# A change to a kernel

A Trainium2 kernel in raw Bass. Each change is traced through the code before it is run; then its result is given, and at the end why.

## The inputs

From the reference program:

~~~python
kernel_name = 'mk_recurrent_d1_jaxref_r8_78caa7'
~~~

The reference program's inputs, by name, type and shape:

~~~text
L0_attn_hidden_states: float32 [2, 1024, 512]
L0_attn_in_proj_w: float32 [10304, 512]
L0_attn_conv_weight: float32 [6144, 4]
L0_attn_conv_bias: float32 [6144]
L0_attn_dt_bias: float32 [64]
L0_attn_A_log: float32 [64]
L0_attn_D: float32 [64]
L0_attn_norm_weight: float32 [4096]
L0_attn_out_proj_w: float32 [512, 4096]
L0_ffn_lora_A: float32 [8, 16, 512]
L0_ffn_lora_B: float32 [8, 512, 16]
L0_ffn_W: float32 [512, 512]
L0_ffn_bias: float32 [512]
L0_ffn_lora_weights: float32 [8]
~~~

## The kernel

This version passes the check below. Parts that the changes do not touch are left out, as marked.

~~~python
from contextlib import ExitStack
import concourse.bass as bass
from concourse import mybir
F32 = mybir.dt.float32
F32R = mybir.dt.float32r
# ... lines 6 to 11 stand in the diff
GC = INNER // GROUPS
GH = HEADS // GROUPS
CONV = INNER + 2 * GROUPS * NS
# ... lines 15 to 20 stand in the diff
NBLK = SEQ // BLK
LORA_N, LORA_R = 8, 16
# ... lines 23 to 26 left out
NB = GROUPS * NBLK * BATCH
N = NB * CPB
TOK = BATCH * NCH
DRAIN = 2
CONV_AT, GATE_AT = 14, 20
NORM_AHEAD = 4
# ... lines 33 to 40 stand in the diff
        self.engine, self.passed = engine, {}
    def wait_ge(self, sem, n):
        if n > self.passed.get(sem.name, 0):
            self.passed[sem.name] = n
            self.engine.wait_ge(sem, n)
def batch(i):
    return i // (NCH * GROUPS)
def group(i):
    return i // NCH
def inner(i):
    return (NCH - 1) * (i // NCH) + min(i % NCH, NCH - 2) + 1
# ... lines 52 to 55 left out
def linear_at(s):
    return s - 4 if 0 <= s - 4 < TOK else None
# ... lines 58 to 64 stand in the diff
    nb, r = i // CPB + 1, i % CPB
    return nb * MT + 2 * r - 1 if r and nb < NB else None
def conv_late(i):
    nb, r = i // CPB + 1, i % CPB
    return nb * MT + 2 * r if r < CPB - 1 and nb < NB else None
def taps_done(k):
    return (TAPS - 1) * (k + 1)
def tile_of(k):
    nb, at = divmod(k, MT)
# ... lines 74 to 87 left out
def heads_bc(ap, n=HD):
    return ap.unsqueeze(2).to_broadcast([P, GH, n])
def by_head(ap):
    return ap.rearrange("p (h c) -> p h c", h=GH)
def build(nc, hidden, w_in_t, conv_w, conv_b, dt_bias, a_log, d_skip, norm_w, w_out_t,
          lora_a, lora_b_t, w_ffn_t, ffn_bias, lora_w, out):
    ctx = ExitStack()
    with ctx:
        def sb(name, shape, dt=F32):
            return ctx.enter_context(nc.sbuf_tensor(name, shape, dt))
        def sem(name):
            return ctx.enter_context(nc.semaphore("s_" + name))
        decays_d = nc.dram_tensor("decays_d", [BATCH, NCH, HEADS, P], F32).ap()
        totals_d = nc.dram_tensor("totals_d", [BATCH, NCH, HEADS], F32).ap()
        prefix_d = nc.dram_tensor("prefix_d", [P, NCH, P], F32).ap()
# ... lines 103 to 108 stand in the diff
        stats = sb("stats", [P, 2, 6])
        xn_hi = sb("xn_hi", [P, KT, SEQ], F32R)
        xn_lo = sb("xn_lo", [P, KT, SEQ], F32R)
        out_sum = sb("out_sum", [P, NCH, DM])
        wconv_hi = sb("wconv_hi", [P, KT, MT * P], F32R)
        wconv_lo = sb("wconv_lo", [P, KT, MT * P], F32R)
        wgate_hi = sb("wgate_hi", [P, KT, GC], F32R)
        wgate_lo = sb("wgate_lo", [P, KT, GC], F32R)
        wout_hi = sb("wout_hi", [P, XT, DM], F32R)
        wout_lo = sb("wout_lo", [P, XT, DM], F32R)
        stage = [sb(f"stage{i}", [P, KT * GC]) for i in range(2)]
        xc = [sb(f"xc{i}", [P, MT, BLK]) for i in range(2)]
        decay = [sb(f"decay{i}", [P, GH * P]) for i in range(3)]
# ... lines 122 to 128 stand in the diff
        cpre = [sb(f"cpre{i}", [P, GH, P]) for i in range(2)]
        ynt_hi = sb("ynt_hi", [P, XT, P], F32R)
        ynt_lo = sb("ynt_lo", [P, XT, P], F32R)
        state = [sb(f"state{i}", [NS, GC]) for i in range(2)]
# ... lines 133 to 135 left out
        x_again = sb("x_again", [P, DM])
        eye8 = sb("eye8", [P, GH, P])
# ... lines 138 to 144 stand in the diff
        dtb_sb = sb("dtb_sb", [P, 1])
        nega_sb = sb("nega_sb", [P, 1])
        loraw_sb = sb("loraw_sb", [P, 1])
        rstd = sb("rstd", [P, NCH])
        mean_square = sb("mean_square", [P, 2])
        rstd_col = sb("rstd_col", [P, 2])
        half = sb("half", [P, 1])
        eps = sb("eps", [P, 1])
        eye = eye8[:, 0, :]
# ... lines 154 to 156 left out
        turned_x, ps_g = bank("turned_x"), bank("ps_g")
        ps_gate, ps_out, ps_y, ps_s = bank("ps_gate"), bank("ps_out"), bank("ps_y"), bank("ps_s")
        turned = [turned_x, ps_g]
        S = {name: sem(name) for name in """
            lora_par par eye loraw lora_b stat mv var half rstd norm turn_x hi lo
            wffn landed_ffn landed_dt mm_ffn ffn_wl ffn_wh ffn_lo biased ffn_copy ffn_act landed_bias ffn_st0 ffn_st1 ffn_st2 ffn_st3
            nega mm_dt z absz e u negc lnu ru cru dt da dexp zero estart dstart pfx mm_pt pt
            st_decays10 st_decays11 st_decays00 st_decays01 st_totals10 st_totals11 st_totals00 st_totals01
            st_prefix0 st_prefix1 landed_totals0 landed_totals1
            landed_stage0 landed_stage1 scaled hi_dt lo_dt hi_cx lo_cx hi_cbc lo_cbc hi_gate lo_gate
            hi_out lo_out
# ... lines 168 to 177 stand in the diff
        landed_decay = [S["landed_decay0"], S["landed_decay1"], S["landed_decay2"]]
        landed_ahead = [S["landed_ahead0"], S["landed_ahead1"], S["landed_ahead2"]]
# ... lines 180 to 210 left out
        def decay_room(i):
            if i in AHEAD:
                at = AHEAD.index(i)
                return stage[1][:, GH * P:] if at == 0 else stage[0][:, (at - 1) * GH * P:at * GH * P]
            return decay[i % 3][:, :]
        def last_room(i):
            return last[AHEAD.index(i)] if i in AHEAD else last[0]
        def decays_landed(i):
            return (landed_ahead[AHEAD.index(i)], 16) if i in AHEAD else (landed_decay[i % 3], 16 * (i // 3 + 1))
        def lasts(i):
            return (S["last_ahead"], AHEAD.index(i)) if i in AHEAD else (S["last"], inner(i))
# ... lines 222 to 230 left out
            return (ps_conv[0], ps_conv[1], ps_y, ps_gate)[t]
        def turns(ps):
# ... lines 233 to 238 stand in the diff
        BEHIND_FFN = ((0, 6), (1, 0))
        def rate_rooms(q):
            b, j = RATES[q]
# ... lines 242 to 253 left out
        def _(e):
# ... lines 255 to 266 left out
            def rate_totals(q):
                b, j = RATES[q]
                first = j * CPB
# ... lines 270 to 289 left out
            def fetch_conv_x(g):
                at = 0 if g == 0 else 1
# ... lines 292 to 302 left out
            def fetch_gate(g):
# ... lines 304 to 309 left out
                e.dma_start(staged(0, GC), in_cols(g % GROUPS * GC, GC)).then_inc(landed_stage[0], 16)
# ... lines 311 to 315 left out
            def fetch_decays(i):
                b, c = batch(i), i % NCH
                if i == AHEAD[0]:
                    w.wait_ge(S["hi_cx"], KT * BATCH * GROUPS)
                    w.wait_ge(S["lo_cx"], KT * BATCH * GROUPS)
                    w.wait_ge(S["hi_cbc"], KT * BATCH * GROUPS)
                    w.wait_ge(S["lo_cbc"], KT * BATCH * GROUPS)
                elif i in AHEAD:
                    w.wait_ge(S["hi_out"], XT * BATCH * GROUPS)
                    w.wait_ge(S["lo_out"], XT * BATCH * GROUPS)
                else:
                    w.wait_ge(S["mm_in"], i - 2)
# ... lines 328 to 332 left out
                g = group(i) % GROUPS
                e.dma_start(decay_room(i), decays_d[b, c, g * GH:(g + 1) * GH, :].rearrange(
                    "h i -> (h i)").partition_broadcast(P)).then_inc(decays_landed(i)[0], 16)
            def fetch_rows(i):
                b, c, k, g = batch(i), i % NCH, later(i) - 1, group(i) % GROUPS
                w.wait_ge(S["mm_in"], i - 1)
                w.wait_ge(st_rows[b, c // CPB], 16)
# ... lines 340 to 345 stand in the diff
                w.wait_ge(st_xn[c % CPB], 32 if c >= CPB else 0)
                for part, xn in enumerate((xn_hi, xn_lo)):
                    e.dma_start(xn_d[part, c], xn[:, :, chunk_cols(c)].bitcast(F32)).then_inc(st_xn[c % CPB], 16)
            def fetch_normed(c):
                w.wait_ge(S["mm_gate"], N // 2 - NCH + (c // CPB + 1) * CPB)
                w.wait_ge(S["mm_conv"], (NB // 2 - NBLK + 1 + c // CPB) * MT)
# ... lines 352 to 354 left out
            def reload_prefix(i):
                c = i - TURN
                w.wait_ge(S["dtx"], i)
                w.wait_ge(S["last"], inner(i - 1))
                w.wait_ge(S["sdec"], decayed(i - 2))
                w.wait_ge(st_prefix[c // CPB], 16)
                e.dma_start(prefix_dt[:, c, :], prefix_d[:, c, :]).then_inc(landed_prefix[c], 16)
                w.wait_ge(st_totals[1, c // CPB], 16)
                e.dma_start(total_bc[:, c * HEADS:(c + 1) * HEADS],
                            totals_d[1, c].partition_broadcast(P)).then_inc(landed_prefix[c], 16)
            def fetch_last(f):
# ... lines 366 to 370 left out
                elif apart(f):
                    w.wait_ge(S["hi_cx"], KT * BATCH * GROUPS)
                    w.wait_ge(S["lo_cx"], KT * BATCH * GROUPS)
                    w.wait_ge(S["hi_cbc"], KT * BATCH * GROUPS)
                    w.wait_ge(S["lo_cbc"], KT * BATCH * GROUPS)
# ... lines 376 to 403 left out
            for s in range(STEPS):
# ... lines 405 to 407 left out
                if t is not None:
                    b, c = token(t)
                    w.wait_ge(S["biased"], t + 1)
# ... lines 411 to 419 left out
                if s == 20:
# ... lines 421 to 426 stand in the diff
                left = BATCH * GROUPS - 1 - g
# ... lines 428 to 434 left out
                if 0 <= i - TURN < NCH:
                    reload_prefix(i)
                    blk, r = divmod(i - TURN, CPB)
                    for c in ((0, 1), (2,), (3,), ())[r]:
# ... lines 439 to 444 stand in the diff
                    store(finished(i - 1))
                if f is not None and f <= NCH:
                    fetch_last(f)
                if i < N and left:
                    if at == 2:
                        fetch_gate(g + 1)
                    if at == 3:
                        fetch_conv_bc(g + 1)
                    if at == 5 and left > 1:
# ... lines 454 to 459 stand in the diff
                w.wait_ge(st_decays[b, j], 16)
                w.wait_ge(st_totals[b, j], 16)
# ... lines 462 to 467 stand in the diff
        def _(e):
            w = Waits(e)
            def split_hi(hi, raw, tiles, done):
                for t in tiles:
                    e.activation(hi[:, t, :], raw[:, t, :], ACT.Copy).then_inc(done, 1)
            def split_gate(g, tiles):
                w.wait_ge(landed_stage[0], 32 + 32 * g)
                for t in tiles:
                    w.wait_ge(S["mm_gate"], NCH * g - CPB + t + 1 if g > 0 else 0)
                    e.activation(wgate_hi[:, :, chunk_cols(t)], staged(0, GC)[:, :, chunk_cols(t)],
                                 ACT.Copy).then_inc(S["hi_gate"], 1)
            def split_conv_x(g, tiles):
                if g == 0:
                    w.wait_ge(landed_stage[0], 16)
                else:
                    w.wait_ge(landed_stage[1], 48 * g)
                    w.wait_ge(S["mm_conv"], (2 * g - 1) * MT + XT)
                split_hi(wconv_hi[:, :, 0:GC], staged(0 if g == 0 else 1, GC), tiles, S["hi_cx"])
            def split_conv_bc(g, tiles):
                w.wait_ge(landed_stage[1], 32 + 48 * g)
                if g > 0:
                    w.wait_ge(S["mm_conv"], 2 * g * MT)
                split_hi(wconv_hi[:, :, GC:], staged(1, 2 * NS), tiles, S["hi_cbc"])
            def conv(k):
                nb, m, blk, tile = tile_of(k)
# ... lines 493 to 495 left out
                if blk == 0:
                    w.wait_ge(S["edge_sum"], (TAPS - 1) * (nb // NBLK))
                    e.activation(tails[:, m, :], ps[:, BLK - TAPS + 1:], ACT.Copy).then_inc(S["tail"], 1)
# ... lines 499 to 507 left out
                first = 0
                if blk:
                    first = TAPS - 1
# ... lines 511 to 513 left out
                e.activation(acc[:, first:], ps[:, first:], ACT.Identity, bias=convb_sb[:, tile, 0:1],
                             scale=tap).then_inc(S["tap0"], 1)
            def silu(k):
                nb, m, blk, tile = tile_of(k)
                w.wait_ge(S["taps"], taps_done(k))
                e.activation(xc[nb % 2][:, m, :], xc[nb % 2][:, m, :], ACT.Silu).then_inc(S["silu"], 1)
            def rate(q, part):
                b, j = RATES[q]
                zs, es, us, ds = rate_rooms(q)
                if part == 0:
# ... lines 524 to 530 left out
                    e.activation(zs, ps_out[:, :], ACT.Identity,
                                 bias=dtb_sb[:, 0:1]).then_inc(S["z"], 1)
# ... lines 533 to 574 left out
            for s in range(STEPS):
# ... lines 576 to 592 left out
                if t is not None:
                    w.wait_ge(S["mm_ffn"], KT + t + 1)
                    w.wait_ge(S["biased"], t - 1)
                    e.activation(ffn_room[t % 2][:, :], (ps_y if t % 2 == 0 else ps_gate)[:, :],
                                 ACT.Copy).then_inc(S["ffn_copy"], 1)
# ... lines 598 to 613 left out
                if s < GATE_AT:
                    for q, n in rate_part(s):
                        rate(q, part_of(q, n))
            steps = prefix_dt[:, :, :].rearrange("p c i -> p (c i)")
            for i in range(N + DRAIN):
                m, u = i - 1, i - DRAIN
                g, at = divmod(i, NCH)
# ... lines 621 to 626 stand in the diff
                    w.wait_ge(S["scaled"], XT * (g + 1))
# ... lines 628 to 655 stand in the diff
                    if m == 0:
                        w.wait_ge(S["mm_pt"], 2)
# ... lines 658 to 672 stand in the diff
                    w.wait_ge(S["yg"], m + 1)
                    w.wait_ge(S["mm_out"], m)
                    w.wait_ge(S["mm_dt"], len(RATES))
                    e.activation(ynt_hi[:, :, :], turns(y_bank(m)), ACT.Copy).then_inc(S["hi2"], 1)
                for k in gated(i):
                    gate_silu(k)
                if i < N:
                    if at == 3 and left:
# ... lines 681 to 683 left out
                    if at == 0:
                        w.wait_ge(landed_stage[0], 48 + 32 * g)
                        w.wait_ge(S["par"], 128)
                        for t in range(XT):
                            tile = g % GROUPS * XT + t
                            e.activation(staged(0, DM)[:, t, :], staged(0, DM)[:, t, :], ACT.Copy,
                                         scale=normw_sb[:, tile:tile + 1]).then_inc(S["scaled"], 1)
# ... lines 691 to 702 left out
        def _(e):
# ... lines 704 to 713 left out
            def norm_apply(t):
# ... lines 715 to 717 left out
                e.tensor_scalar(buf, buf, mean_var[:, c, 0:1], rstd[:, c:c + 1], ALU.subtract,
                                ALU.mult).then_inc(S["norm"], 1)
            def norm_lo(t):
# ... lines 721 to 727 left out
                e.tensor_tensor(xn_lo[:, :, cols], turns(ps), xn_hi[:, :, cols].bitcast(F32),
                                ALU.subtract).then_inc(S["lo"], 1)
            def taps(k):
                nb, m, blk, tile = tile_of(k)
                ps, acc = ps_conv[k % 2], xc[nb % 2][:, m, :]
                w.wait_ge(S["tap0"], k + 1)
                for d in range(1, TAPS):
# ... lines 735 to 740 stand in the diff
                heads = slice(0, HEADS)
                def starts(buf):
                    return buf.rearrange("p (c i) -> p c i", i=P)[heads, :, 0:1]
                if part == 1:
# ... lines 745 to 747 left out
                    e.scalar_tensor_tensor(es, zs, -1.0, zs, ALU.mult, ALU.min).then_inc(S["absz"], 1)
# ... lines 749 to 753 left out
                elif part == 3:
                    w.wait_ge(S["ru"], q + 1)
                    e.tensor_tensor(es, es, us, ALU.mult).then_inc(S["cru"], 1)
# ... lines 757 to 763 left out
                    e.tensor_scalar(us, ds, nega_sb[:, 0:1], EXP_ZERO, ALU.mult, ALU.max).then_inc(S["da"], 1)
# ... lines 765 to 775 left out
            for s in range(STEPS):
# ... lines 777 to 788 left out
                if s == 1:
                    w.wait_ge(S["lora_par"], 16)
                    e.tensor_scalar(loraw_sb[:, :], loraw_sb[:, :], LORA_SCALE, None, ALU.mult).then_inc(S["loraw"], 1)
                    w.wait_ge(S["wffn"], 32)
                    w.wait_ge(S["loraw"], 1)
                    e.tensor_scalar(lora_bs_sb, lora_b_sb, loraw_sb[:, 0:1], None, ALU.mult).then_inc(S["lora_b"], 1)
# ... lines 795 to 806 left out
                if s == 6:
                    w.wait_ge(S["nega"], 2)
                    e.tensor_scalar(nega_sb[:, :], nega_sb[:, :], -1.0, None, ALU.mult).then_inc(S["nega"], 1)
# ... lines 810 to 812 left out
                if CONV_AT < s <= CONV_AT + MT:
                    taps(s - 1 - CONV_AT)
# ... lines 815 to 820 stand in the diff
                w.wait_ge(S["osum"], sums)
                w.wait_ge(S["ffn_act"], f + 1)
                e.tensor_tensor(acc, acc, factor, ALU.mult).then_inc(S["fin1"], 1)
# ... lines 824 to 831 left out
            def fin_rest(u, f):
# ... lines 833 to 836 left out
                e.tensor_tensor(ps_out[:, :], ps_out[:, :], factor, ALU.mult).then_inc(S["fin1"], 1)
# ... lines 838 to 840 left out
            def step_sizes(i):
                g = group(i) % GROUPS
                return prefix_dt[:, i % NCH, HEADS + g * GH:HEADS + (g + 1) * GH]
            def scan(i):
                d = decay_room(i)
                w.wait_ge(*decays_landed(i))
                w.wait_ge(S["eye"], 2)
                e.tensor_tensor_scan(d, d, eye8[:, :, :].rearrange("p h i -> p (h i)"), 0.0,
                                     ALU.mult, ALU.add).then_inc(scanned(i)[0], 1)
                if i % NCH < NCH - 1:
                    w.wait_ge(*scanned(i))
# ... lines 852 to 866 stand in the diff
                    w.wait_ge(S["last"], inner(TAIL))
                e.tensor_tensor(by_head(d), by_head(d), ps_g[:, P:2 * P].unsqueeze(1).to_broadcast([P, GH, P]),
                                ALU.mult).then_inc(S["M"], 1)
            for i in range(N + DRAIN):
                m, u = i - 1, i - DRAIN
                cm = m % NCH
# ... lines 873 to 898 stand in the diff
                    e.tensor_tensor(y_bank(m)[:, :], y_bank(m)[:, :], skip[:, :], ALU.add).then_inc(S["y"], 1)
                if 0 <= m < N and cm < NCH - 1:
                    new = state[(group(m) + cm) % 2]
                    w.wait_ge(S["mm_u"], inner(m))
                    w.wait_ge(S["sdec"], decayed(m - 1) if m > 0 else 0)
                    if cm > 0:
                        e.tensor_tensor(new[:, :], ps_s[:, :], new[:, :], ALU.add).then_inc(S["state"], 1)
                    else:
                        w.wait_ge(S["mm_in"], m - 1)
                        e.tensor_copy(new[:, :], ps_s[:, :]).then_inc(S["state"], 1)
                if 0 <= m < N:
                    w.wait_ge(S["square"], m + 1)
                    w.wait_ge(S["sgate"], m // CPB * CPB + CPB)
                    e.tensor_tensor(turns(y_bank(m)), turns(y_bank(m)), gate_of(m), ALU.mult).then_inc(S["yg"], 1)
                if TAIL < i < N:
                    mixing_matrix(i)
                if u >= 0:
                    acc, scale = out_sum[:, u % NCH, :], rstd_col[:, u % 2:u % 2 + 1]
                    if u < N - 1:
                        w.wait_ge(S["mm_out"], u + 1)
                        w.wait_ge(S["rstd2"], u + 1)
                    if group(u) % GROUPS == 0:
                        if batch(u) > 0:
                            w.wait_ge(S["stored"], 16 * (u % NCH + 1))
                        e.tensor_scalar(acc, ps_out[:, :], scale, None, ALU.mult).then_inc(S["osum"], 1)
                    elif u == N - 1:
# ... lines 925 to 927 left out
                        w.wait_ge(S["rstd2"], u + 1)
# ... lines 929 to 957 left out
        def _(e):
# ... lines 959 to 1018 left out
            for s in range(STEPS):
# ... lines 1020 to 1034 left out
                if t is not None:
# ... lines 1036 to 1038 left out
                    e.tensor_tensor(ffn_out[t % CPB], ffn_room[t % 2][:, :], bias_sb, ALU.add).then_inc(S["biased"], 1)
# ... lines 1040 to 1045 left out
            def left_of_state(i):
                k = later(i) - 1
                w.wait_ge(landed_rows[k % 2], 16 * (k // 2 + 1))
                w.wait_ge(S["silu"], conv_no(i // CPB, XT + 1) + 1)
# ... lines 1050 to 1055 stand in the diff
                if u >= 0:
                    col = slice(u % 2, u % 2 + 1)
                    w.wait_ge(S["var2"], u + 1)
                    w.wait_ge(S["osum"], u - 1)
                    e.tensor_tensor(rstd_col[:, col], mean_square[:, col], half[:, :], ALU.pow).then_inc(S["rstd2"], 1)
                if i < N:
                    g, at = divmod(i, NCH)
                    left = BATCH * GROUPS - 1 - g
                    if at == 1:
                        if g == 0:
                            w.wait_ge(S["last"], inner(i))
                        split_out(g, range(XT))
                    if at == 3 and left:
                        split_conv_x(g + 1, range(KT))
                    if at == 4 and left:
                        split_gate(g + 1, (0, 1))
                    if at == 5 and left:
# ... lines 1073 to 1078 stand in the diff
                    bm, cm, gm = batch(m), m % NCH, group(m) % GROUPS
                    w.wait_ge(S["square"], m + 1)
                    e.tensor_tensor(square[:, 0:2 * P], square[:, 0:2 * P], square[:, 2 * P:], ALU.add).then_inc(S["sum1"], 1)
                    w.wait_ge(S["sum1"], m + 1)
                    w.wait_ge(S["mm_ssq"], m)
                    e.tensor_tensor(square_sum[:, :], square[:, 0:P], square[:, P:2 * P], ALU.add).then_inc(S["sum2"], 1)
                    if cm < NCH - 2:
                        new, dec = state[(group(m) + cm) % 2], state[(group(m) + cm + 1) % 2]
                        w.wait_ge(S["state"], inner(m))
                        if bm == 0:
                            w.wait_ge(S["pt"], 3 + (cm + 1) // CPB)
                            w.wait_ge(landed_totals[(cm + 1) // CPB], 16)
                        else:
                            w.wait_ge(landed_prefix[cm + 1], 32)
                        w.wait_ge(S["mm_in"], m + 1 if cm > 0 else m)
                        w.wait_ge(S["sdec"], decayed(m - 1) if m > 0 else 0)
                        first = (cm + 1) * HEADS + gm * GH
                        e.tensor_tensor(by_head(dec[:, :]), by_head(new[:, :]), heads_bc(total_bc[:, first:first + GH]),
                                        ALU.mult).then_inc(S["sdec"], 1)
                if i < N:
                    nb, gi = i // CPB, group(i) % GROUPS
                    w.wait_ge(S["silu"], max(conv_no(nb, t) for t in range(XT)) + 1)
                    w.wait_ge(S["par"], 128)
                    w.wait_ge(S["y"], i)
                    w.wait_ge(S["biased"], TOK)
                    e.tensor_tensor(turns(skip), xc[nb % 2][:, 0:XT, block_cols(i % NCH)],
                                    dskip_sb[:, gi * XT:(gi + 1) * XT].unsqueeze(2).to_broadcast([P, XT, P]),
                                    ALU.mult).then_inc(S["skip"], 1)
# ... lines 1107 to 1112 left out
        def _(e):
# ... lines 1114 to 1145 left out
            def conv(k):
                nb, m, blk, tile = tile_of(k)
# ... lines 1148 to 1158 left out
                def xn_lo_ready():
                    w.wait_ge(S["lo"], ready)
# ... lines 1161 to 1163 left out
            def rate(q, part):
                b, j = RATES[q]
                if part == 0:
# ... lines 1167 to 1170 left out
                    passes(ps_out[:, :], (lambda t: dt_hi[:, t, :], lambda t: dt_lo[:, t, :]),
                           xn_cols(slice(j * BLK, (j + 1) * BLK)), KT,
                           lambda: w.wait_ge(S["lo_dt"], KT), lambda: w.wait_ge(S["lo"], ready), S["mm_dt"])
                elif part == 5:
                    ds = rate_rooms(q)[3]
                    w.wait_ge(S["pfx"], q + 1)
                    w.wait_ge(S["pt"], q)
                    for i in range(CPB - 1):
                        e.transpose(ps_s[:, i * P:(i + 1) * P], ds[:, i * P:(i + 1) * P], eye)
                    e.transpose(ps_s[:, (CPB - 1) * P:], ds[:, (CPB - 1) * P:], eye).then_inc(S["mm_pt"], 1)
            def gate(k):
                t, blk, group_no = k % XT, k // XT % NBLK, k // NCH
                w.wait_ge(S["ffn_copy"], TOK if k > 0 else TOK - 1)
                w.wait_ge(S["sgate"], k if k > CPB else k - 1)
                w.wait_ge(S["hi_gate"], XT * group_no + t + 1)
                w.wait_ge(S["hi"], TOK if k >= XT else NCH + CPB)
                w.wait_ge(S["lo"], TOK if k >= XT else NCH + CPB)
                if k >= N // 2:
                    w.wait_ge(landed_xn[blk], 32 * CPB)
# ... lines 1190 to 1204 stand in the diff
                    w.wait_ge(S["wffn"], 32)
                    lora((0, 1))
                if 1 <= s <= TOK:
# ... lines 1208 to 1210 left out
                for q, n in rate_part(s):
                    if part_of(q, n) in (0, 5) and s < GATE_AT and (q, n) not in BEHIND_FFN:
# ... lines 1213 to 1217 left out
                if t is not None:
# ... lines 1219 to 1222 left out
                    passes((ps_y if t % 2 == 0 else ps_gate)[:, :], xn_cols(chunk_cols(c)),
                           weights(wout_hi, wout_lo, slice(0, DM)), KT,
                           lambda: w.wait_ge(S["lo"], t + 1), lambda: w.wait_ge(S["ffn_lo"], KT), S["mm_ffn"])
                for q, n in rate_part(s):
                    if (q, n) in BEHIND_FFN:
# ... lines 1228 to 1235 stand in the diff
                w.wait_ge(S["eye"], 3)
                w.wait_ge(S["sum2"], u + 1)
                w.wait_ge(S["M"], min(u + DRAIN, N))
                halves(ps_g[:, 2 * P:2 * P + 1], square_sum[:, :], ones[:, :]).then_inc(S["mm_ssq"], 1)
# ... lines 1240 to 1243 left out
            def output(u):
                gu = group(u)
                w.wait_ge(S["z"], len(RATES))
# ... lines 1247 to 1255 left out
            for i in range(N + DRAIN):
                m, u = i - 1, i - DRAIN
                xb, cc = xc[i // CPB % 2], block_cols(i % NCH)
# ... lines 1259 to 1261 left out
                if 0 <= m < N:
                    mx, dx = decay_room(m), dtx[m % 2]
                    w.wait_ge(S["M"], m + 1)
                    w.wait_ge(S["sgate"], CPB - 1)
                    w.wait_ge(S["dtx"], m + 1)
                    w.wait_ge(S["lo2"], m if m < TAIL else m - 1)
                    if m >= TAIL:
                        w.wait_ge(S["sgate"], N)
                    if cm > 0:
                        w.wait_ge(S["state"], inner(m - 1))
                        w.wait_ge(S["cpre"], later(m))
                        before, c_left = state[(gm + cm - 1) % 2], cpre[(later(m) - 1) % 2]
                    for two in range(0, GH, 2):
                        for h in (two, two + 1):
                            y_h = y_bank(m)[h % 2 * HD:(h % 2 + 1) * HD, h // 2 * P:(h // 2 + 1) * P]
                            mixed = e.matmul(y_h, dx[:, h * HD:(h + 1) * HD], mx[:, h * P:(h + 1) * P], start=True,
                                             stop=cm == 0, skip_group_check=True)
                        if cm > 0:
                            for h in (two, two + 1):
                                y_h = y_bank(m)[h % 2 * HD:(h % 2 + 1) * HD, h // 2 * P:(h // 2 + 1) * P]
                                mixed = e.matmul(y_h, before[:, h * HD:(h + 1) * HD], c_left[:, h, :], start=False,
                                                 stop=True, skip_group_check=True)
                    mixed.then_inc(S["mm_in"], 1)
# ... lines 1285 to 1302 stand in the diff
                    conv(conv_early(i))
                for k in gated(i):
                    gate(k)
                late_first = i < N and conv_early(i) is None and conv_late(i) is not None
# ... lines 1307 to 1321 stand in the diff
    import numpy as np
    import concourse.bacc as bacc
    from concourse.bass_utils import run_bass_kernel_spmd
    lay = np.ascontiguousarray
    def by_group(a):
        x, bc = a[:INNER // P].reshape(GROUPS, XT, P, -1), a[INNER // P:].reshape(2, GROUPS, P, -1).swapaxes(0, 1)
        return lay(np.concatenate([x, bc], axis=1).transpose(2, 0, 1, 3).reshape(P, CONV // P, -1))
    arrays = {
# ... lines 1330 to 1335 left out
        "d_skip": lay(np.repeat(np.asarray(L0_attn_D), HD).reshape(INNER // P, P).T),
# ... lines 1337 to 1340 left out
        "w_ffn_t": lay(np.asarray(L0_ffn_W).T),
# ... lines 1342 to 1348 stand in the diff
    build(nc, *args, out)
    r = run_bass_kernel_spmd(nc, [arrays], core_ids=[0])
    return r.results[0]["out"]
~~~

## The check

Each version is built for the chip and then run in the instruction-level simulator with its race detector on. The run must end, and the outputs must be finite and agree with the reference within bounds. A version can fail by a data race, a semaphore race, a deadlock, NaN or inf, wrong values, a read of memory that it has not written, or a refusal by the build. The simulator fills memory that was never written with NaN and refuses most reads of bytes that still belong to an earlier tile.

## Change 1, to the kernel above

~~~diff
--- before.py
+++ after.py
@@ -6,6 +6,7 @@
 ALU = mybir.AluOpType
 ACT = mybir.ActivationFunctionType
 P = 128
+SQ = 32
 BATCH, SEQ, DM = 2, 1024, 512
 HEADS, HD, NS, GROUPS, TAPS = 64, 64, 128, 8, 4
 INNER = HEADS * HD
@@ -15,6 +16,8 @@
 KT = DM // P
 XT = GC // P
 MT = XT + 2
+TT = XT + 1
+QUADS = P // SQ
 BLK = 512
 NCH = SEQ // P
 CPB = BLK // P
@@ -33,8 +36,6 @@
 STEPS = GATE_AT + CPB + 2
 TURN = N // 2 - NCH + 1
 TAIL = N - CPB
-SCALED_DTX = N - 8
-SCALED_XW = N - 8
 AHEAD = (N - 1, N - 3, N - 2)
 class Waits:
     def __init__(self, engine):
@@ -58,7 +59,7 @@
 def decayed(i):
     return (NCH - 2) * (i // NCH) + min(i % NCH, NCH - 3) + 1
 def tile_order(nb):
-    return (1, 0, 3, 2, 5, 4) if nb == NB // 2 else tuple(range(MT))
+    return (1, 0, 3, 2, 4, 5) if nb == NB // 2 else tuple(range(MT))
 def conv_no(nb, m):
     return nb * MT + tile_order(nb).index(m)
 def conv_early(i):
@@ -103,6 +104,7 @@
         rows_d = nc.dram_tensor("rows_d", [BATCH, NCH, HEADS, P], F32).ap()
         ffn_d = nc.dram_tensor("ffn_d", [BATCH, NCH, P, DM], F32).ap()
         xn_d = nc.dram_tensor("xn_d", [2, NCH, P, KT, P], F32).ap()
+        turned_d = nc.dram_tensor("turned_d", [2, P, QUADS, TT * SQ], F32).ap()
         normw_sb = sb("normw_sb", [P, INNER // P])
         dskip_sb = sb("dskip_sb", [P, INNER // P])
         mean_var = sb("mean_var", [P, NCH, 2])
@@ -122,7 +124,9 @@
         dtx = [sb(f"dtx{i}", [P, GC]) for i in range(2)]
         skip = sb("skip", [P, GC])
         xw = sb("xw", [P, GC])
-        b_tok = sb("b_tok", [P, NS])
+        squares = sb("squares", [P, QUADS, TT, SQ])
+        x_tok = [sb(f"x_tok{i}", [P, QUADS, XT, SQ]) for i in range(2)]
+        b_tok = [sb(f"b_tok{i}", [P, NS]) for i in range(2)]
         square = sb("square", [P, GC])
         square_sum = sb("square_sum", [P, P])
         sgate = sb("sgate", [P, CPB, CPB, P])
@@ -138,7 +142,7 @@
         tails = sb("tails", [P, MT, TAPS - 1])
         edge = sb("edge", [P, MT, TAPS - 1])
         edge_in = sb("edge_in", [P, MT, TAPS - 1])
-        last = [sb(f"last{i}", [P, GH, 1]) for i in range(3)]
+        last = [sb(f"last{i}", [P, GH, 2]) for i in range(3)]
         ones = sb("ones", [P, 1])
         convw_sb = sb("convw_sb", [P, CONV // P, TAPS])
         convb_sb = sb("convb_sb", [P, CONV // P, 1])
@@ -168,10 +172,11 @@
             mm_conv tap0 tail edge_in edge_sum taps silu
             landed_decay0 landed_decay1 landed_decay2 landed_ahead0 landed_ahead1 landed_ahead2 scan_ahead last_ahead
             landed_rows0 landed_rows1 st_rows10 st_rows11 st_rows00 st_rows01
-            mm_t dtx scan last xw mm_bt b_tok mm_g M skip cpre mm_gate sgate mm_in mm_u
+            turned st_turned landed_tok0 landed_tok1 dtx scan last xw mm_g M skip cpre mm_gate sgate mm_in mm_u
             y state sdec square sum1 sum2 mm_ssq var2 rstd2 yg hi2 lo2 mm_out osum
             landed_io landed_io_apart st_xn0 st_xn1 st_xn2 st_xn3 landed_xn0 landed_xn1 fin1 fin2 last_out stored
             """.split()}
+        landed_tok = [S["landed_tok0"], S["landed_tok1"]]
         landed_x = [sem(f"landed_x{c}") for c in range(NCH)]
         landed_prefix = [sem(f"landed_prefix{c}") for c in range(NCH)]
         landed_stage = [S["landed_stage0"], S["landed_stage1"]]
@@ -233,6 +238,10 @@
             return ps[:, :].rearrange("p (t c) -> p t c", t=KT)
         def chunk_cols(c):
             return slice(c * P, (c + 1) * P)
+        def head_of(tokens, h):
+            return tokens[:, h % 2 * 2:h % 2 * 2 + 2, h // 2, :]
+        def x_of(tokens):
+            return tokens[:, :, :, :].rearrange("p a t i -> p t a i")
         def block_cols(c):
             return chunk_cols(c % CPB)
         RATES = [(1, 0), (1, 1), (0, 0), (0, 1)]
@@ -340,6 +349,23 @@
                 e.dma_start(cpre[k % 2][:, :, :].rearrange("p h i -> p (h i)"),
                             rows_d[b, c, g * GH:(g + 1) * GH, :].rearrange("h i -> (h i)").partition_broadcast(P)
                             ).then_inc(landed_rows[k % 2], 16)
+            def store_turned(i):
+                w.wait_ge(S["turned"], i + 1)
+                w.wait_ge(landed_tok[i % 2], 32 * (i // 2))
+                for a in range(QUADS):
+                    e.dma_start(turned_d[i % 2, :, a, :].rearrange("(b j) c -> j b c", j=SQ),
+                                squares[a * SQ:(a + 1) * SQ, :, :, :].rearrange("j b t i -> j b (t i)")
+                                ).then_inc(S["st_turned"], 16)
+            def fetch_tokens(i):
+                w.wait_ge(S["st_turned"], 16 * QUADS * (i + 1))
+                if i >= 2:
+                    w.wait_ge(S["dtx"], i - 1)
+                    w.wait_ge(S["xw"], inner(i - 2))
+                    w.wait_ge(S["mm_u"], inner(i - 2))
+                e.dma_start(x_tok[i % 2][:, :, :, :].rearrange("p a t i -> p a (t i)"),
+                            turned_d[i % 2, :, :, 0:P]).then_inc(landed_tok[i % 2], 16)
+                e.dma_start(b_tok[i % 2][:, :].rearrange("p (a i) -> p a i", i=SQ),
+                            turned_d[i % 2, :, :, P:P + SQ]).then_inc(landed_tok[i % 2], 16)
             def keep_normed(c):
                 w.wait_ge(S["hi"], c + 1)
                 w.wait_ge(S["lo"], c + 1)
@@ -421,6 +447,9 @@
                     fetch_decays(0)
                 if s == 22:
                     fetch_out(0)
+                if s == 23:
+                    store_turned(0)
+                    fetch_tokens(0)
             for i in range(N + DRAIN):
                 f = finished(i)
                 g, at = divmod(i, NCH)
@@ -439,6 +468,8 @@
                         fetch_normed(blk * CPB + c)
                 if i + 1 < N and (i + 1) % NCH:
                     fetch_rows(i + 1)
+                if i + 1 < N:
+                    store_turned(i + 1)
                 if f is not None and f > NCH:
                     fetch_last(f)
                 if i > 0 and finished(i - 1) is not None:
@@ -454,6 +485,8 @@
                         fetch_conv_x(g + 2)
                     if at == 6:
                         fetch_out(g + 1)
+                if i + 1 < N:
+                    fetch_tokens(i + 1)
             store(TOK - 1)
             w.wait_ge(S["stored"], 16 * TOK)
             for b, j in RATES:
@@ -462,6 +495,7 @@
                 w.wait_ge(st_rows[b, j], 16)
             for st in ffn_st:
                 w.wait_ge(st, 16 * TOK // CPB)
+            w.wait_ge(S["st_turned"], 16 * QUADS * N)
             for j in range(NBLK):
                 w.wait_ge(st_prefix[j], 16)
         @block.scalar
@@ -621,6 +655,12 @@
                 left = BATCH * GROUPS - 1 - g
                 if 0 <= m < N and conv_late(m) is not None:
                     conv(conv_late(m))
+                if u >= 0:
+                    w.wait_ge(S["mm_ssq"], u + 1)
+                    w.wait_ge(S["rstd2"], u - 1)
+                    w.wait_ge(S["half"], 2)
+                    e.activation(mean_square[:, u % 2:u % 2 + 1], ps_g[:, 2 * P:2 * P + 1], ACT.Identity, bias=eps[:, :],
+                                 scale=1.0 / GC).then_inc(S["var2"], 1)
                 if 0 <= m < N and conv_late(m) is not None:
                     silu(conv_late(m))
                 if i < N and at == 1:
@@ -628,28 +668,18 @@
                     w.wait_ge(S["mm_ffn"], KT + TOK)
                     w.wait_ge(S["mm_out"], NCH * g)
                     split_hi(wout_hi, staged(0, DM), range(XT), S["hi_out"])
-                if SCALED_DTX <= i < N:
-                    w.wait_ge(S["mm_t"], i + 1)
-                    w.wait_ge(landed_prefix[at], 32)
+                if i < N:
+                    w.wait_ge(landed_tok[i % 2], 32 * (i // 2 + 1))
+                    if batch(i) == 0:
+                        w.wait_ge(S["pt"], 3 + at // CPB)
+                    else:
+                        w.wait_ge(landed_prefix[at], 32)
                     w.wait_ge(S["mm_in"], i - 1)
                     first = at * P + HEADS + g % GROUPS * GH
-                    for h in range(GH - 1):
-                        e.activation(dtx[i % 2][:, h * HD:(h + 1) * HD], turned_x[:, h * HD:(h + 1) * HD], ACT.Copy,
-                                     scale=steps[:, first + h:first + h + 1])
-                    e.activation(dtx[i % 2][:, (GH - 1) * HD:], turned_x[:, (GH - 1) * HD:], ACT.Copy,
-                                 scale=steps[:, first + GH - 1:first + GH]).then_inc(S["dtx"], 1)
-                if i < N and at < NCH - 1:
-                    w.wait_ge(S["mm_bt"], inner(i))
-                    w.wait_ge(S["mm_u"], inner(i) - 1)
-                    e.activation(b_tok[:, :], ps_g[:, 0:P], ACT.Copy).then_inc(S["b_tok"], 1)
-                if u >= 0:
-                    w.wait_ge(S["mm_ssq"], u + 1)
-                    w.wait_ge(S["rstd2"], u - 1)
-                    w.wait_ge(S["half"], 2)
-                    if i < N and at < NCH - 1:
-                        w.wait_ge(S["mm_bt"], inner(i))
-                    e.activation(mean_square[:, u % 2:u % 2 + 1], ps_g[:, 2 * P:2 * P + 1], ACT.Identity, bias=eps[:, :],
-                                 scale=1.0 / GC).then_inc(S["var2"], 1)
+                    for h in range(GH):
+                        scaled = e.activation(dtx[i % 2][:, h * HD:(h + 1) * HD].rearrange("p (a i) -> p a i", i=SQ),
+                                              head_of(x_tok[i % 2], h), ACT.Copy, scale=steps[:, first + h:first + h + 1])
+                    scaled.then_inc(S["dtx"], 1)
                 if 0 <= m < N:
                     w.wait_ge(S["y"], m + 1)
                     w.wait_ge(S["sum2"], m)
@@ -658,15 +688,6 @@
                         w.wait_ge(S["dstart"], 2)
                         w.wait_ge(st_rows[1, 1], 16)
                     e.activation(square[:, :], y_bank(m)[:, :], ACT.Square).then_inc(S["square"], 1)
-                if SCALED_XW <= i < N - 1:
-                    w.wait_ge(S["mm_t"], i + 1)
-                    w.wait_ge(*lasts(i))
-                    w.wait_ge(S["mm_u"], inner(i) - 1)
-                    for h in range(GH - 1):
-                        e.activation(xw[:, h * HD:(h + 1) * HD], turned_x[:, h * HD:(h + 1) * HD], ACT.Copy,
-                                     scale=last_room(i)[:, h, 0:1])
-                    e.activation(xw[:, (GH - 1) * HD:], turned_x[:, (GH - 1) * HD:], ACT.Copy,
-                                 scale=last_room(i)[:, GH - 1, 0:1]).then_inc(S["xw"], 1)
                 if i < N and conv_early(i) is not None:
                     conv(conv_early(i))
                 if 0 <= m < N:
@@ -735,6 +756,13 @@
                     w.wait_ge(S["taps"], taps_done(k - 1) + d - 1 if d > 1 else 0)
                     e.scalar_tensor_tensor(acc[:, d:], ps[:, 0:BLK - d], convw_sb[:, tile, TAPS - 1 - d:TAPS - d],
                                            acc[:, d:], ALU.mult, ALU.add).then_inc(S["taps"], 1)
+            def turn(i):
+                nb = i // CPB
+                w.wait_ge(S["silu"], max(conv_no(nb, t) for t in range(TT)) + 1)
+                w.wait_ge(S["st_turned"], 16 * QUADS * i)
+                e.transpose(squares[:, :, :, :].rearrange("p b t i -> p t b i"),
+                            xc[nb % 2][:, 0:TT, block_cols(i % NCH)].rearrange("p t (b j) -> p t b j", j=SQ)
+                            ).then_inc(S["turned"], 1)
             def rate(q, part):
                 b, j = RATES[q]
                 zs, es, us, ds = rate_rooms(q)
@@ -815,6 +843,8 @@
                 for q, n in rate_part(s):
                     if q < 3:
                         rate(q, part_of(q, n))
+                if s == GATE_AT + 3:
+                    turn(0)
             def fin(f, sums):
                 acc = out_sum[:, f % NCH, :]
                 factor, addend, _ = last_rooms(f)
@@ -852,15 +882,14 @@
                     w.wait_ge(S["xw"], inner(i) - 1 if i <= TAIL else 0)
                     if i in AHEAD:
                         w.wait_ge(landed_prefix[i % NCH], 32)
-                    e.tensor_tensor(last_room(i)[:, :, :], by_head(d)[:, :, P - 1:P], step_sizes(i).unsqueeze(2),
+                    e.tensor_tensor(last_room(i)[:, :, :], by_head(d)[:, :, P - 1:P].to_broadcast([P, GH, 2]),
+                                    step_sizes(i).unsqueeze(2).to_broadcast([P, GH, 2]),
                                     ALU.mult).then_inc(lasts(i)[0], 1)
             def mixing_matrix(i):
                 u, d = i - DRAIN, decay_room(i)
                 w.wait_ge(*scanned(i))
                 w.wait_ge(S["mm_g"], i + 1)
                 w.wait_ge(S["var2"], u + 1 if u >= 0 else 0)
-                if i % NCH < NCH - 1:
-                    w.wait_ge(S["b_tok"], inner(i))
                 if i < N - 1:
                     w.wait_ge(*lasts(i))
                 else:
@@ -873,26 +902,16 @@
                 if 0 <= m < N and conv_late(m) is not None:
                     taps(conv_late(m))
                 if i < N:
-                    b, c, g = batch(i), i % NCH, group(i) % GROUPS
-                    dx, step_size = dtx[i % 2], step_sizes(i)
+                    b, c = batch(i), i % NCH
                     if b == 0:
                         w.wait_ge(S["pt"], 3 + c // CPB)
                         w.wait_ge(landed_totals[c // CPB], 16)
                     else:
                         w.wait_ge(landed_prefix[c], 32)
-                    if i < SCALED_DTX:
-                        w.wait_ge(S["mm_t"], i + 1)
-                        w.wait_ge(S["mm_in"], i - 1)
-                        e.tensor_tensor(by_head(dx[:, :]), by_head(turned_x[:, :]), heads_bc(step_size),
-                                        ALU.mult).then_inc(S["dtx"], 1)
                     if i <= TAIL:
                         scan(i)
-                    if c < NCH - 1 and i < SCALED_XW:
-                        w.wait_ge(S["last"], inner(i))
-                        w.wait_ge(S["biased"], TOK)
-                        w.wait_ge(S["mm_u"], inner(i) - 1)
-                        e.tensor_tensor(by_head(xw[:, :]), by_head(turned_x[:, :]),
-                                        last[0][:, :, :].to_broadcast([P, GH, HD]), ALU.mult).then_inc(S["xw"], 1)
+                    if i + 1 < N:
+                        turn(i + 1)
                 if 0 <= m < N:
                     w.wait_ge(S["mm_in"], m + 1)
                     w.wait_ge(S["skip"], m + 1)
@@ -1050,6 +1069,14 @@
                 e.tensor_tensor(cpre[k % 2][:, :, :], cpre[k % 2][:, :, :],
                                 xc[i // CPB % 2][:, XT + 1, block_cols(i % NCH)].unsqueeze(1).to_broadcast(
                                     [P, GH, P]), ALU.mult).then_inc(S["cpre"], 1)
+            def scale_x(i):
+                w.wait_ge(landed_tok[i % 2], 32 * (i // 2 + 1))
+                w.wait_ge(*lasts(i))
+                w.wait_ge(S["biased"], TOK)
+                w.wait_ge(S["mm_u"], inner(i) - 1)
+                weight = last_room(i)[:, :, :].rearrange("p (t h) a -> p t (h a)", t=XT)
+                e.tensor_tensor(xw[:, :].rearrange("p (t a i) -> p t a i", t=XT, a=QUADS), x_of(x_tok[i % 2]),
+                                weight.unsqueeze(3).to_broadcast([P, XT, QUADS, SQ]), ALU.mult).then_inc(S["xw"], 1)
             for i in range(N + DRAIN):
                 m, u = i - 1, i - DRAIN
                 f = finished(i)
@@ -1073,6 +1100,8 @@
                         split_conv_bc(g + 1, range(KT))
                     if at == 6 and left:
                         split_gate(g + 1, (2, 3))
+                if i < N and i % NCH < NCH - 1:
+                    scale_x(i)
                 if i < N and i % NCH > 0:
                     left_of_state(i)
                 if 0 <= m < N:
@@ -1190,15 +1219,6 @@
                 passes(gate_bank(k)[:, :], weights(wgate_hi, wgate_lo, chunk_cols(t)),
                        xn_cols(slice(blk * BLK, (blk + 1) * BLK)), KT,
                        lambda: w.wait_ge(S["lo_gate"], XT * group_no + t + 1), lambda: None, S["mm_gate"])
-            def turn_xc(i):
-                nb = i // CPB
-                w.wait_ge(S["lo"], TOK - 1)
-                w.wait_ge(S["dtx"], i)
-                w.wait_ge(S["xw"], inner(i - 1) if i > 0 else 0)
-                for t in range(XT):
-                    w.wait_ge(S["silu"], conv_no(nb, t) + 1)
-                    tr = e.transpose(turned_x[:, t * P:(t + 1) * P], xc[nb % 2][:, t, block_cols(i % NCH)], eye)
-                tr.then_inc(S["mm_t"], 1)
             for s in range(STEPS):
                 if s == 2:
                     w.wait_ge(S["lora_b"], 1)
@@ -1228,8 +1248,6 @@
                         rate(q, part_of(q, n))
                 if GATE_AT <= s < GATE_AT + CPB:
                     gate(s - GATE_AT)
-                if s == GATE_AT + 2:
-                    turn_xc(0)
                 if s == GATE_AT + CPB - 1:
                     rate(3, 5)
             def sum_squares(u):
@@ -1285,18 +1303,11 @@
                 if i < N:
                     w.wait_ge(S["silu"], max(conv_no(i // CPB, t) for t in (XT, XT + 1)) + 1)
                     w.wait_ge(S["var2"], u if u >= 0 else 0)
-                    w.wait_ge(S["b_tok"], inner(m) if m >= 0 else 0)
                     w.wait_ge(S["M"], i)
                     w.wait_ge(S["lo"], TOK)
                     halves(ps_g[:, P:2 * P], xb[:, XT, cc], xb[:, XT + 1, cc]).then_inc(S["mm_g"], 1)
                 if 0 <= u < N - 1:
                     sum_squares(u)
-                if i < N and i % NCH < NCH - 1:
-                    w.wait_ge(S["silu"], conv_no(i // CPB, XT) + 1)
-                    w.wait_ge(S["M"], i)
-                    w.wait_ge(S["var2"], u if u >= 0 else 0)
-                    w.wait_ge(S["lo"], TOK)
-                    e.transpose(ps_g[:, 0:P], xb[:, XT, cc], eye).then_inc(S["mm_bt"], 1)
                 if TAIL < i:
                     output(u)
                 if i < N and conv_early(i) is not None:
@@ -1307,15 +1318,13 @@
                 if late_first:
                     conv(conv_late(i))
                 if i < N and i % NCH < NCH - 1:
-                    w.wait_ge(S["pt"], 3 if i < 3 else 4)
-                    w.wait_ge(S["b_tok"], inner(i))
+                    w.wait_ge(S["pt"], len(RATES))
+                    w.wait_ge(landed_tok[i % 2], 32 * (i // 2 + 1))
                     w.wait_ge(S["xw"], inner(i))
                     w.wait_ge(S["state"], inner(m) if m >= 0 else 0)
-                    e.matmul(ps_s[:, :], b_tok[:, :], xw[:, :], start=True, stop=True).then_inc(S["mm_u"], 1)
+                    e.matmul(ps_s[:, :], b_tok[i % 2][:, :], xw[:, :], start=True, stop=True).then_inc(S["mm_u"], 1)
                 if i < N and conv_late(i) is not None and not late_first:
                     conv(conv_late(i))
-                if i + 1 < N:
-                    turn_xc(i + 1)
 def kernel(L0_attn_hidden_states, L0_attn_in_proj_w, L0_attn_conv_weight, L0_attn_conv_bias, L0_attn_dt_bias,
            L0_attn_A_log, L0_attn_D, L0_attn_norm_weight, L0_attn_out_proj_w, L0_ffn_lora_A, L0_ffn_lora_B,
            L0_ffn_W, L0_ffn_bias, L0_ffn_lora_weights):
@@ -1342,7 +1351,8 @@
         "ffn_bias": lay(L0_ffn_bias),
         "lora_w": lay(np.repeat(np.asarray(L0_ffn_lora_weights), LORA_R)).reshape(LORA_N * LORA_R, 1),
     }
-    nc = bacc.Bacc("TRN2", target_bir_lowering=False, num_devices=1)
+    nc = bacc.Bacc("TRN2", target_bir_lowering=False, num_devices=1,
+                   dynamic_dma_scratch_size=4096)
     args = [nc.dram_tensor(name, a.shape, mybir.dt.from_np(a.dtype), kind="ExternalInput").ap()
             for name, a in arrays.items()]
     out = nc.dram_tensor("out", (BATCH, SEQ, DM), F32, kind="ExternalOutput").ap()
~~~

### Trace

1. The diff, in order.
   - Constants: SQ=32, TT=5, QUADS=4; the SCALED_* names go; tile order of block NB//2 becomes (1,0,3,2,4,5).
   - Memory: DRAM `turned_d`; SBUF `squares`, `x_tok` x2, `b_tok` x2; `last` becomes two wide. Semaphores `turned`, `st_turned`, `landed_tok0/1` arrive; `mm_t`, `mm_bt`, `b_tok` go.
   - Sync: `store_turned`, `fetch_tokens`, a closing wait.
   - Scalar: var2 moves up, `dtx` for every i, no b_tok copy, no `xw`.
   - Vector: `turn`, wider `last`, no `dtx` or `xw`.
   - GpSimd: `scale_x`.
   - TensorE: `turn_xc` and the B transpose go; `mm_u` waits change.
   - Build: DMA scratch of 4096.

2. Sizes. GC=512, XT=4, MT=6, GH=8, NCH=8, CPB=4, N=128, NB=32, TAIL=124, TURN=57. `inner(i)` counts chunks other than each group's eighth, through i.

3. Is the index mapping right? The Trainium skill (VectorE) says a Vector transpose gives independent 32x32 blocks. So `squares[a*32+j, b, t, i] = xc[a*32+i, t, b*32+j]`. The store `"(b j) c -> j b c"` puts it at token b*32+j, quadrant a, column t*32+i. `x_tok` takes columns 0:128, `b_tok` 128:160 as a*32+i. Channel t*128+a*32+i is therefore right.

4. Heads. `head_of` for h=3 takes quadrants 2:4 of tile 1: channels 192 to 255, head 3. In `scale_x`, `last` viewed `"p (t h) a -> p t (h a)"` gives [P,4,4]; quadrants 0,1 use the even head, 2,3 the odd. Output `xw` is t,a,i in channel order. All are three free dimensions and SBUF only, so GpSimd touches no PSUM.

5. DMA shapes: the store is [32,4,160] on both sides with partitions in dim 0; the fetches are [128,4,128] and [128,4,32], contiguous last. Legal. The Vector transpose is fp32 with four-dimensional patterns; the Trainium skill does not give a dtype limit for it. Each innermost run is exactly 32, so blocks match in both patterns.

6. Can `squares` be overwritten while stored? `turn(i)` waits `16 * QUADS * i`: i=0 none, i=1 64, i=127 8128, exactly all stores through i-1. Can those increments mix? `fetch_tokens(i)` waits 64*(i+1) before sync can issue store i+1, so only complete totals satisfy it.

7. `turned_d[i%2]`: store 2 waits `landed_tok[0]` at 32, the two DMAs of fetch 0; store 127 waits 32*63. Fetch i waits for every store of i, so DMA completion orders the DRAM read.

8. `x_tok`/`b_tok` reuse: fetch 2 waits dtx 1, xw 1, mm_u 1; fetch 9 waits dtx 8, xw 7, mm_u 7, right since chunk 7 has no xw. Readers wait `32 * (i // 2 + 1)` on their own engines.

9. A new reader of `xc` is the Vector turn. Could scalar conv overwrite block nb-2 too early? The first such conv is late conv k=6nb, at scalar iteration 4(nb-1)+1. Scalar iteration 4(nb-1) has already waited tokens of that chunk, hence its store, hence `turned`, later than the turn of the preceding block's last chunk. Ordered.

10. Does `turn(4nb)` in Vector iteration 4nb-1 starve? It needs conv positions 0..4, also in block 16 because tile 4 now sits fifth. Position 4 is late at r=2; its taps open Vector iteration 4nb-1, and its silu follows scalar var2. That var2 needs `sum_squares(u)`, behind `mm_in(m)` and `mm_g(i)` of the current block and M through i-1. None needs this iteration's turn. No cycle.

11. var2 moved up. `mm_g(4nb)` needs the silu of position 5. The top of the scalar loop is printed and holds no early silu, so it must follow `conv(conv_early(i))` in iteration 4nb-1, in lines left out. Var2 was already a wait ahead of that conv.

12. ps_g: `mm_g(i)` waits M i and var2 u; `sum_squares(u)` waits M i; `mixing_matrix` waits `mm_g` i+1 and var2 u+1. With columns 0:P unused, the removed b_tok waits guarded nothing that remains. `lo` TOK stays ahead of `mm_g`, protecting the old norm reads.

13. ps_s and `pt`: xw moved off Vector, so its transitive order against the fourth prefix copy is lost. `w.wait_ge(S["pt"], len(RATES))` now states it. Can pt 4 come too late? The fourth transpose into ps_s precedes the main loop, and the old `mm_u(0)` overwrote that bank, so its copy had to be finished before then.

14. GpSimd order: `scale_x(i)` sits behind the splits. Would `split_gate` at 8g+4 wait for a gate that TensorE reaches only after `mm_u(8g+4)`? The old code already had `cpre(8g+4)` behind that split, needed at the top of TensorE iteration 8g+5. So the gates fall in iteration 8g+4 or earlier, and `gate(k)` precedes `mm_u` there. `split_conv_bc` at 5 needs conv through position 5, issued at 8g+3. No cycle in printed lines.

15. Sync order: `fetch_tokens(i+1)` follows weight fetches. `fetch_out(g+1)` at 6 may wait for scalar gate splits whose place is left out; a split at 7 would cycle with dtx. The lines do not show it, so nothing is counted.

16. `last` reuse: `scan(i)` still waits xw inner(i)-1, and the AHEAD rooms are separate. `lasts(125)`=1 and `lasts(126)`=2 match AHEAD order. `xw` reuse waits mm_u inner(i)-1. dtx reuse waits mm_in i-1. `reload_prefix(57)` waits dtx 57, so chunk 56's read of column 0 is over.

17. Space: about 2560+4096+512+96 bytes added, 12 KiB returned if the scratch was the 16 KiB that the Trainium skill's SBUF page gives. The printed DMAs sit on sync, whose descriptors need no SBUF ring. The total cannot be formed.

18. Weighing: no printed fault on any buffer. Riskiest is the reuse of `squares` and `turned_d` through DMA, closed by `w.wait_ge(S["st_turned"], 16 * QUADS * i)` and `w.wait_ge(landed_tok[i % 2], 32 * (i // 2))`. What remains is a hang through unseen split positions, or a refusal of the transpose pattern. The forecast is that the version passes.

Verdict before the run: it passes the check (chance of passing: 76 in 100).

### Result

The version passed the check. It also gave the right result on a Trainium2 chip.

## Why change 1 passed

A near version failed with a data race:

~~~text
PsumBankConflict: PSUM bank conflict (core 0): PE WRITE(ps_s) and the earlier Activation READ(ps_s) both use PSUM bank 7, partitions 0-31, and nothing orders them: the earlier instruction is Activation instruction #107 and engine PE is only synchronized with Activation instructions through #105.
Prior Instruction I-2619 : ACT Activation wait:S[s_st_prefix1]>=16 out=[dt.float32@prefix_dt_set+512:[[1024, 128], [1, 512]]] in=[dt.float32@ps_s_set:[[512, 128], [1, 512]], 0, 1, 0] func=ActivationFunctionType.Copy  update:S[s_pt]++1
[cut]
~~~

From that version to this one:

~~~diff
--- before.py
+++ after.py
@@ -1319,5 +1319,5 @@
                     conv(conv_late(i))
                 if i < N and i % NCH < NCH - 1:
-                    w.wait_ge(S["pt"], 3 if i < 3 else 4)
+                    w.wait_ge(S["pt"], len(RATES))
                     w.wait_ge(landed_tok[i % 2], 32 * (i // 2 + 1))
                     w.wait_ge(S["xw"], inner(i))
~~~

The weak place is PSUM bank `ps_s`, handed over from the set-up prefix copies to the state matmul. The fourth copy is a Scalar Activation that reads `ps_s` and increments `pt`. The near version's message names that read (waiting `S[s_st_prefix1]>=16`, instruction #107) against a TensorE write of `ps_s`, with TensorE synchronized only through #105.

Its wait `3 if i < 3 else 4` asked for only three of the four copies before the state matmuls of chunks 0 to 2. For the very first one, the other waits there did not help. `landed_tok` comes through Vector and sync, and `xw` through GpSimd from `last`. On Vector, `w.wait_ge(S["pt"], 3 + c // CPB)` asks for only 3 in the first chunks.

The passing kernel had the same `pt` line. Its matmul also waited `S["b_tok"]`, incremented by a main-loop Scalar Activation, likely queued behind the fourth copy; the copy's place is left out. The change removes that wait and states the order directly: `w.wait_ge(S["pt"], len(RATES))`, which is 4.

The deciding rule is in the message: two engines may not use one bank and quadrant unordered. The Trainium skill's PSUM page says the same of the chip, where it raises a collision error.

The trace in hindsight. The forecast was right. Step 13 decided it: it found the `ps_s` hazard and the closing line. Its explanation is false: "xw moved off Vector, so its transitive order against the fourth prefix copy is lost". The printed Vector path to `xw` waited only for `pt` 3 at chunk 0; the lost order was likely the `b_tok` wait on a Scalar instruction. Step 12 tested the removed `b_tok` waits against `ps_g` only; its "guarded nothing that remains" is too broad, since the one before the state matmul likely also guarded `ps_s`. Steps 11, 14 and 15 rested partly on left-out lines, and step 13 inferred the copy's timing. Step 17 could not total the space. The result settles the doubts left open: the hang through unseen split positions, the legality of the patterned Vector transpose, and the space.

To carry over. When a change removes a copy on one engine and the wait on it, check which earlier instructions of that engine the wait also ordered, especially earlier reads of the PSUM bank about to be overwritten. Compare the threshold that remains with the number of those reads.
